# A change to a kernel

A Trainium2 kernel in raw Bass. Each change is traced through the code before it is run; then its result is given, and at the end why.

## The inputs

From the reference program:

~~~python
kernel_name = 'mk_adaln_d2_jaxref_r8_11a483'
~~~

The reference program's inputs, by name, type and shape:

~~~text
L0_attn_inputs: float32 [8, 1024, 128]
L0_attn_Wq: float32 [128, 32]
L0_attn_Wk: float32 [128, 32]
L0_attn_Wvdown: float32 [128, 32]
L0_attn_Wvup: float32 [32, 128]
L0_ffn_Wg: float32 [128, 128]
L0_ffn_bg: float32 [128]
L0_ffn_We: float32 [8, 128, 128]
L0_ffn_be: float32 [8, 128]
L0_c: float32 [8, 128]
L0_wmod: float32 [128, 768]
L1_attn_Wq: float32 [128, 128]
L1_attn_Wk: float32 [128, 128]
L1_attn_Wv: float32 [128, 128]
L1_attn_Wout: float32 [128, 128]
L1_attn_bout: float32 [128]
L1_ffn_W1: float32 [8, 512, 128]
L1_ffn_b1: float32 [8, 512]
L1_ffn_W2: float32 [8, 128, 512]
L1_ffn_b2: float32 [8, 128]
L1_c: float32 [8, 128]
L1_wmod: float32 [128, 768]
~~~

## The kernel

This version passes the check below. Parts that the changes do not touch are left out, as marked.

~~~python
import numpy as np
import concourse.bass as bass
import concourse.mybir as mybir
F32 = mybir.dt.float32
BF16 = mybir.dt.bfloat16
F16 = mybir.dt.float16
U32 = mybir.dt.uint32
ALU = mybir.AluOpType
ACT = mybir.ActivationFunctionType
AX = mybir.AxisListType
P = 128
B, N, C = 8, 1024, 128
T = N // P
D0 = 32
EXPERTS = 8
HEADS, DH = 16, 8
INTER = 512
KC = INTER // P
BANK = 512
# ... lines 20 to 24 left out
PARTS = 3
# ... lines 26 to 39 left out
GROUP = 1
GROUPS = HEADS // 2 // GROUP
SLOTS = 4
# ... lines 43 to 86 left out
BACK_LINE = [(0, ("sums_load",)), (6, ("sums",)), (2, ("sums_out",)), (3, ("sums_in",)), (5, ("numerators", 0)), (1, ("numerators", 1)),
             (2, ("wout_mm", 0)), (3, ("wout_mm", 1)), (1, ("stats_b", 0, 0)), (1, ("stats_b", 0, 1)), (1, ("stats_b", 1, 0)),
             (2, ("apply_b", 0)), (1, ("stats_b", 1, 1)), (1, ("apply_b", 1)), (1, ("x_wff",)), (3, ("channels_b", 0)), (2, ("ffn", 0)),
             (1, ("channels_b", 1)), (2, ("ffn", 1))]
STRAIGHT = (HEADS // 2 - 2, HEADS // 2 - 1)
LAST_BESIDE = [(-26, ("sums_load",)), (-22, ("sums",)), (-20, ("sums_out",)), (-19, ("sums_in",)), (-18, ("last_weights",)),
               (-13, ("last_sums", 0, 0)), (-12, ("last_sums", 0, 1)), (-11, ("spread", 0, 0)), (-10, ("spread", 0, 1)),
               (-9, ("numerators", 0)), (-8, ("last_wout", 0, 0)), (-8, ("numerators", 1)), (-6, ("last_wout", 0, 1)),
               (-4, ("wout_mm", 0)), (-2, ("wout_mm", 1))]
LAST_LINE = [("last_sums", 1, 0), ("last_sums", 1, 1), ("spread", 1, 0), ("spread", 1, 1), ("last_wout", 1, 0), ("stats_b", 0, 0), ("stats_b", 0, 1),
             ("last_wout", 1, 1), ("stats_b", 1, 0), ("stats_b", 1, 1), ("apply_b", 0), ("apply_b", 1), ("x_wff_half", 0),
             ("x_wff_half", 1), ("channels_b", 0), ("ffn", 0), ("channels_b", 1), ("ffn", 1)]
# ... lines 99 to 105 stand in the diff
FRONT_FROM, WEIGHTS_FROM, BACK_FROM, LOAD_BEFORE = -200, 90, 132, 11
SWITCH, LIGHT = 0.9, 5.1
def quarters(*stage):
    return [(*stage, half, part) for half in range(2) for part in range(2)]
def lay_out():
    at, filled, busy = {}, set(), {"dve": set(), "act": set()}
# ... lines 112 to 131 left out
        put(NM_LINE, pair, UNITS * (pair + 1) - 2 * LEAD)
    put(WEIGHTS_LINE, 0, WEIGHTS_FROM)
    put(BACK_LINE, 0, BACK_FROM)
    put(front_line(), 0, FRONT_FROM)
    for half in range(HALVES):
        put(half_line(half), 0, at["up", 0, half] + 1)
# ... lines 138 to 144 stand in the diff
softmax 0 2, scores 0 3 0, exp0 0 2, times_v 0 1, transpose_p 0 2 0, softmax 0 3, scores 0 4 0, exp0 0 3, sums0 0 0, scores 0 4 1, transpose_p 0 3 0,
transpose_p 0 3 1, scores 0 5 0, exp0 0 4, softmax 0 4, scores 0 5 1, times_v 0 2, times_v 0 3, transpose_p 0 4 0, transpose_p 0 4 1, softmax 0 5,
# ... lines 147 to 155 stand in the diff
transpose_p 1 0 0, parts 0 1 0, moe_a 0 7, moe 0 7, softmax 1 1, exp0 1 1, residual 0 1, v1 0 0, stats 0 2 1 0, times_v 1 0, stats 0 2 1 1,
scores 1 2 0, channels 0 2 1, transpose_p 1 1 0, qk1 0 0 1, apply 0 2 1, softmax 1 2, parts 0 0 1, qk1 0 1 1, scores 1 3 0, v1 0 1, exp0 1 2,
parts 0 1 1, transpose_p 1 2 0, times_v 1 1, sums0 1 0, exp0 1 3, scores 1 4 0, scores 1 4 1, transpose_p 1 3 0, transpose_p 1 3 1, softmax 1 3,
softmax 1 4, times_v 1 2, scores 1 5 0, exp0 1 4, scores 1 5 1, transpose_p 1 4 0, transpose_p 1 4 1, softmax 1 5"""
def make_plan():
    first = [(name, *map(int, at)) for name, *at in (words.split() for words in ALONE.split(","))]
# ... lines 162 to 197 left out
        for left, (cost, at) in best.items():
# ... lines 199 to 222 left out
        self.bank, self.filled, self.by, self.emptied, self.before = bank, filled, by, emptied, before
def side_table(first, plan, last):
    table, held, counts, filled = {}, {}, {"act": 0, "dve": 0}, 0
    steps = [s for at in sorted(plan) for s in plan[at]]
    for stages, banks in ((first, 2 * BUFFERS + 1), (steps, 1), (last, 2 * BUFFERS + 1)):
# ... lines 228 to 250 left out
    def wait_ge(self, sem, value):
        if value > self.waited.get(sem.name, 0):
            self.waited[sem.name] = value
            self.e.wait_ge(sem, value)
    def tally(self, instruction):
        instruction.then_inc(self.own, 1)
        self.count += 1
        return self.count
SEMAPHORES = """pe_own act_own dve_own pool_own
zero_column in_c in_qk in_first in_rest in_x0 in_x1 in_x2 in_x3 be3_in
# ... lines 261 to 267 stand in the diff
w12_in wout x_bias sums_in numer_in recip over_sums_out over_sums_in numer stats_b small_b xn_b x_wff last_zero last_weights out0 out1""".split()
def build(nc, ctx, x_in, Wq0, Wk0, Wvdown, Wvup, Wg, bg, We, be, c0, wmod0,
          Wq1, Wk1, Wv1, Wout, bout, W1, b1, W2, b2, c1, wmod1, consts, select, out):
    S = {name: ctx.enter_context(nc.semaphore(name)) for name in SEMAPHORES}
    first, plan, last = make_plan()
    values_at = value_table(plan)
    copied_at = {h: units[-1] // UNITS for h, units in values_at.items() if units and units[-1] % UNITS == UNITS - 1}
    side, before_steps = side_table(first, plan, last)
    unit_order, unit_at = unit_table()
    def sb(name, shape, dt=F32):
        return ctx.enter_context(nc.sbuf_tensor(name, shape, dt))
    pv_psum = ctx.enter_context(nc.psum_tensor("pv_psum", [P, BANK], F32))
# ... lines 280 to 283 left out
    ident, tril, iota8 = const_sb[:, 0:P], const_sb[:, P:2 * P], const_sb[:, 2 * P:]
    ident_bf = sb("ident_bf", [P, P], BF16)
    ident_half = sb("ident_half", [P, P], F16)
# ... lines 287 to 289 left out
    wg, we = sb("wg", [C, C]), sb("we", [C, EXPERTS, C])
    bg_rows, bout_rows = sb("bg_rows", [P, C]), sb("bout_rows", [P, C])
    be3 = sb("be3", [P, C], BF16)
    wT1 = sb("wT1", [P, 4, P])
    b1_nat, b1T, b2_sb = sb("b1_nat", [B * KC, P]), sb("b1T", [P, B * KC]), sb("b2_sb", [P, C])
    cT = sb("cT", [C, 2, B])
    modT = sb("modT", [C, 2, 4, B])
    qk_scale, over_scales, limits, most = sb("qk_scale", [P, 2, B]), sb("over_scales", [P, B]), sb("limits", [P, 3 * B + 2]), sb("most", [P, 2, B])
    mod_squares, w_squares = sb("mod_squares", [C, 2, B]), sb("w_squares", [C, 2])
    ones_column = sb("ones_column", [C, 1])
    gate_sb = sb("gate_sb", [P, 4, C])
    gates = [sb(f"gates{i}", [P, 4, C]) for i in range(3)]
    xs = [sb(f"x{i}", [P, T, C]) for i in range(4)]
    xn_f, hT_f = sb("xn_f", [P, T, C]), sb("hT_f", [C, N])
# ... lines 304 to 308 left out
    hT0, g0 = sb("hT0", [C, N]), sb("g0", [C, N])
    rest, q1_rest = sb("rest", [P, N]), sb("q1_rest", [P, N])
    v0 = sb("v0", [P, T, D0])
# ... lines 312 to 315 left out
    nm0, rs0, acc0, e0 = sb("nm0", [P, T]), sb("rs0", [P, T]), sb("acc0", [P, T]), sb("e0", [P, T])
# ... lines 317 to 321 left out
    onehot = sb("onehot", [P, T, PARTS, EXPERTS], BF16)
    onehotT = sb("onehotT", [P, N], BF16)
    masks = sb("masks", [C, EXPERTS, N], BF16)
    hm = [sb(f"hm{i}", [C, EXPERTS, P]) for i in range(2)]
# ... lines 326 to 336 left out
    nm, nm_r = sb("nm", [P, 2, T]), sb("nm_r", [P, 2, T])
# ... lines 338 to 341 left out
    last_weights = [hm[0][:, 2 * i:2 * i + 2, :] for i in range(2)]
# ... lines 343 to 350 left out
    w2T = sb("w2T", [P, KC, C])
# ... lines 352 to 358 left out
    wff = sb("wff", [C, 2, C])
# ... lines 360 to 386 left out
        at = unit_at[kind, n]
        before = unit_order[at - BUFFERS] if at >= BUFFERS else None
# ... lines 389 to 399 left out
    def store_parts(queue, b, w, half, some=slice(None)):
        cols = halves(half)[1]
        for r0, r1, part in PART_RUNS[w][some]:
            src = qk1_parts[w][:, part:part + r1 - r0, cols] if w else qk1_parts[w][:, part:part + 1, cols].broadcast_to([P, r1 - r0, BANK])
            dst = products_dram[b % 2, w, r0:r1, :, cols].rearrange("r p n -> p r n")
            queue.dma_start(dst, src).then_inc(S[f"parts{w}"], 16)
    def fetch_operands(queue, g, w):
        b, slot, p0 = g // GROUPS, g % SLOTS, (g % GROUPS) * GROUP
# ... lines 408 to 415 left out
    def tensor_program():
        e, pe = nc.tensor, Engine(nc.tensor, S["pe_own"])
        def empty(key):
            u = side[key]
            if u.before:
                pe.wait_ge(S["side_" + u.before.by], u.before.emptied)
            return psum[u.bank]
# ... lines 423 to 437 left out
        pe.wait_ge(S["in_c"], 48)
# ... lines 439 to 451 left out
        def gate_products():
# ... lines 453 to 457 left out
        def weights_natural():
            pe.wait_ge(S["in_rest"], 15 * 16)
            pe.wait_ge(S["gate"], 1)
            for j in range(4):
                m = e.transpose(pv_psum[:, j * P:(j + 1) * P], w_nat[:, j, :], ident)
            m.then_inc(S["w_transposed"], 1)
        def weights_late():
# ... lines 465 to 479 stand in the diff
            tiled(v, batch_row(b), gate_sb[:, :, :].rearrange("p j c -> p (j c)"), True, True).then_inc(S["side_filled"], 1)
        def transposes(v, xn, half):
            for j in range(4):
                m = e.transpose(v[:, j * P:(j + 1) * P], xn[:, 4 * half + j, :], ident)
            m.then_inc(S["side_filled"], 1)
        def channels(b, which, half):
            v = empty(("channels", b, which, half))
            pe.wait_ge(*norm("xn", b, which, half))
            transposes(v, xn_f if which else xn_attn, half)
        def g0_stage(b, half):
# ... lines 490 to 492 left out
            tiled(v, a0[:, :], hT0[:, halves(half)[1]], True, True).then_inc(S["side_filled"], 1)
        def v0_stage(b):
# ... lines 495 to 500 left out
        def scores(b, i, c):
# ... lines 502 to 505 left out
            tiled(v[:, 0:w], g0[:, i * P:(i + 1) * P], hT0[:, at:at + w], True, True).then_inc(S["side_filled"], 1)
        def transpose_p(b, i, c):
            v = empty(("transpose_p", b, i, c))
            pe.wait_ge(S["p0"], b * T + i + 1)
# ... lines 510 to 512 left out
        def times_v(b, i):
# ... lines 514 to 516 left out
            pe.wait_ge(S["later"], b + 1)
# ... lines 518 to 522 left out
        def up(b, half):
            v = empty(("up", b, half))
            emptied("times_v", b, 4 * half + 3)
            pe.wait_ge(S["up_weights"], b + 1)
            pe.wait_ge(S["low_zero"], 2)
            four(v, lambda j: low[:, 4 * half + j, :], wvub[:, :])
        def wg_stage(b, half):
# ... lines 530 to 532 left out
        def onehotT_stage(b, half):
            ohT = empty(("onehotT", b, half)).bitcast(BF16)
            pe.wait_ge(S[f"onehot{half}"], b + 1)
# ... lines 536 to 539 left out
        def moe_a(b, t):
# ... lines 541 to 544 left out
            pe.wait_ge(S["hm"], b * T + t + 1)
# ... lines 546 to 552 left out
        def qk1(b, w, half):
            v = empty(("qk1", b, w, half))
            emptied("channels", b, 2, half)
            tiled(v, wT1[:, w, :], hT_f[:, halves(half)[1]], True, True).then_inc(S["side_filled"], 1)
# ... lines 557 to 560 left out
        def nm_stage(pair):
            v = empty(("nm", pair)).bitcast(F16)[0:HALF_PARTS * 2 * T, 0:P]
            pe.wait_ge(S["nm_split"], pair + 1)
            pe.wait_ge(S["ident_half"], 1)
            e.transpose(v, nm_parts[:, :, :, :].rearrange("p h r i -> p (h r i)"), ident_half[:, :]).then_inc(S["side_filled"], 1)
# ... lines 566 to 576 left out
        def wff_stage(b):
# ... lines 578 to 580 left out
            tiled(v[:, C:2 * C], batch_row(b), b2_sb[:, :], False, True).then_inc(S["side_filled"], 1)
        def wout_mm(b, half):
            v = empty(("wout_mm", b, half))
            pe.wait_ge(S["numer"], 2 * b + half + 1)
            pe.wait_ge(S["wout"], b + 1)
            rows = heads_of(b)[1]
            four(v, lambda j: numer[rows, (4 * half + j) * P:(4 * half + j + 1) * P], woutb[rows, :])
        def last_sums(b, i, half):
# ... lines 589 to 594 left out
        def spread(b, i, half):
# ... lines 596 to 602 left out
        def last_wout(b, i, half):
            v = empty(("last_wout", b, i, half))
            emptied("spread", b, i, half)
            pe.wait_ge(S["last_weights"], 128)
            for part in range(2):
                for k in range(2):
                    at, j = half * QUARTER + k * P, 2 * part + k
                    m = tiled(v[:, j * C:(j + 1) * C], last_numer[i][:, at:at + P], last_weights[i][:, part, :], True, True)
            m.then_inc(S["side_filled"], 1)
        def channels_b(b, half):
            v = empty(("channels_b", b, half))
            pe.wait_ge(S["xn_b"], 2 * b + half + 1)
            transposes(v, xn_b, half)
        def ffn(b, half):
            v = empty(("ffn", b, half))
# ... lines 618 to 624 stand in the diff
            buffer, before = unit(kind, n)
            if before:
                pe.wait_ge(S[before[0] + "_done"], before[1] + 1)
            return buffer
        def max_scores(n):
            pair, i, half = n // (2 * T), n // 2 % T, n % 2
# ... lines 631 to 646 left out
        def values(n):
            pair, kb, half = n // (2 * T), n // 2 % T, n % 2
            b, hp = divmod(pair, HEADS // 2)
            if n % (2 * T) == 0:
                pe.wait_ge(S["pv_zero"], 1)
# ... lines 652 to 661 left out
        def keep_busy(count):
            pe.wait_ge(S["ident_bf"], 1)
            pe.wait_ge(S["zero_column"], 1)
            pe.wait_ge(S["pv_zero"], 1)
# ... lines 666 to 695 left out
    def scalar_program():
        e, act = nc.scalar, Engine(nc.scalar, S["act_own"])
        over_scale = [e.alloc_register(f"over_scale{b}") for b in range(B)]
        def filled(*key):
            act.wait_ge(S["side_filled"], side[key].filled)
            return psum[side[key].bank]
# ... lines 702 to 713 left out
        def weights_natural():
# ... lines 715 to 717 left out
        def weights_late():
            act.wait_ge(S["mod_mm1"], 1)
            e.copy(b1T[:, :], pv_psum[:, P:P + B * KC]).then_inc(S["b1T"], 1)
        early = {WEIGHTS_AT[0]: weights_natural, WEIGHTS_AT[1]: weights_late}
        def gates_stage(b):
# ... lines 723 to 728 left out
        def channels(b, which, half):
# ... lines 730 to 741 left out
        def g0_stage(b, half):
# ... lines 743 to 746 left out
        def v0_stage(b):
# ... lines 748 to 751 left out
        def times_v(b, i):
# ... lines 753 to 756 left out
        def scores(b, i, c):
# ... lines 758 to 779 left out
        def gating(b, half, part):
# ... lines 781 to 786 left out
        def onehotT_stage(b, half):
            v, cols = filled("onehotT", b, half), halves(half)[1]
            if b:
                act.wait_ge(S["side_filled"], side["moe", b - 1, 4 * half + 3].filled)
                act.wait_ge(S[f"masks_out{half}"], 16 * b)
            act.wait_ge(S["zero_rows"], 2)
            e.copy(onehotT[0:PARTS * EXPERTS, cols], v.bitcast(BF16)[0:PARTS * EXPERTS, 0:BANK]).then_inc(S["side_act"], 1)
        def moe(b, t):
# ... lines 795 to 797 left out
            e.activation(xn_f[:, t, :], v[:, 0:C], ACT.Relu, scale=gp[:, t:t + 1]).then_inc(S["side_act"], 1)
        def qk1(b, w, half):
            v, cols = filled("qk1", b, w, half), halves(half)[1]
            act.wait_ge(S["scales"], 1)
# ... lines 802 to 804 left out
            if w:
                act.wait_ge(S["side_filled"], side["channels", b, 2, half].filled)
# ... lines 807 to 809 left out
        def parts(b, w, half):
# ... lines 811 to 822 left out
        def w2T_stage(b):
            v = filled("w2T", b)
            if b:
                act.wait_ge(S["side_filled"], side["wff", b - 1].filled)
            e.copy(w2T[:, :, :].rearrange("p k c -> p (k c)"), v).then_inc(S["side_act"], 1)
        def channels_b(b, half):
            v = filled("channels_b", b, half)
            if b:
                act.wait_ge(S["side_filled"], side["ffn", b - 1, 1].filled)
            e.activation(hT_b[:, halves(half)[1]], v, ACT.Identity, scale=modT[:, 1, 3, b:b + 1], bias=modT[:, 1, 2, b:b + 1]).then_inc(S["side_act"], 1)
        stages = {"gates": gates_stage, "channels": channels, "g0": g0_stage, "v0": v0_stage, "times_v": times_v, "scores": scores, "exp0": exp0,
                  "transpose_p": transpose_p, "gating": gating, "onehotT": onehotT_stage, "moe": moe, "qk1": qk1, "parts": parts, "v1": v1_stage,
                  "nm": nm_stage, "w2T": w2T_stage, "channels_b": channels_b}
        def exps(n):
# ... lines 837 to 839 left out
            act.wait_ge(S["side_filled"], side["times_v", 0, T - 1].filled)
            e.activation(p_sb[n % KEPT][:, :, :], unit("exp", n)[0][:, :, :], ACT.Exp, scale=over_scale[n // (2 * PERIOD)]).then_inc(S["exp_done"], 1)
        def copy_values(pair):
# ... lines 843 to 845 left out
            if pair == PAIRS - 1:
                act.wait_ge(S["side_dve"], side["spread", B - 1, 0, 1].emptied)
            if pair < PAIRS - 1:
                e.copy(o_sb[:, :], pv_psum[:, :]).then_inc(S["pv_copied"], 1)
                return
            for half in range(HALVES):
                cols = slice(half * QUARTER, (half + 1) * QUARTER)
                e.copy(o_sb[:, cols], pv_psum[:, cols]).then_inc(S["pv_copied"], 1)
        for name, *at in first:
            if (name, *at) in early:
# ... lines 856 to 861 stand in the diff
            if 0 <= h < PAIRS * UNITS:
                exps(h)
            if h in copied_at:
                copy_values(copied_at[h])
            for name, *at in plan.get(h, ()):
                if name in stages:
                    stages[name](*at)
# ... lines 869 to 871 left out
    def vector_program():
        e, dve = nc.vector, Engine(nc.vector, S["dve_own"])
        def after(instruction):
            dve.wait_ge(dve.own, dve.tally(instruction))
        def filled(*key):
            dve.wait_ge(S["side_filled"], side[key].filled)
            return psum[side[key].bank]
# ... lines 879 to 904 left out
        def stats(b, which, half, part):
            if which == 0:
                dve.wait_ge(*loaded(b))
            if which == 1:
                dve.wait_ge(S["side_dve"], side["up", b, half].emptied)
# ... lines 910 to 913 left out
        def apply(b, which, half):
# ... lines 915 to 925 left out
        e.tensor_tensor(c_e[:, :, :], c_e[:, :, :], c_sb[:, :, :], op=ALU.mult).then_inc(S["c_silu"], 1)
        apply(0, 0, 0)
        def modulations(l, bank):
# ... lines 929 to 931 left out
            e.tensor_scalar(modT[:, l, 1::2, :], view[:, 1::2, :], 1.0, None, ALU.add).then_inc(S["mod"], 1)
        modulations(0, psum[5])
        apply(0, 0, 1)
        def gate_rows():
            e.tensor_copy(ident_bf[:, :], ident).then_inc(S["ident_bf"], 1)
            dve.wait_ge(S["gate_mm"], 1)
            gate_view = pv_psum[0:B, :].rearrange("p (j c) -> p j c", c=C)
            dve.wait_ge(S["zero_rows"], 4)
# ... lines 940 to 944 left out
            e.scalar_tensor_tensor(flat, sign2, -1.0, flat, ALU.add, ALU.mult).then_inc(S["gate"], 1)
            for v in v1:
                e.memset(v[:, :, :, DH:VW], 1.0).then_inc(S["v1_ones"], 1)
            dve.wait_ge(S["in_rest"], 15 * 16)
            after(e.tensor_copy(be_parts[:, 0, :], be_f[:, :]))
            after(e.tensor_tensor(be_r[:, :], be_f[:, :], be_parts[:, 0, :], op=ALU.subtract))
            after(e.tensor_copy(be_parts[:, 1, :], be_r[:, :]))
            e.tensor_tensor(be_parts[:, 2, :], be_r[:, :], be_parts[:, 1, :], op=ALU.subtract).then_inc(S["be_split"], 1)
# ... lines 953 to 968 stand in the diff
            e.reciprocal(over_scales[:, :], over_scales[:, :]).then_inc(S["scales"], 1)
        def parts(b, w, half):
            if b:
                return
            dve.wait_ge(S["side_act"], side["qk1", b, w, half].emptied)
            p, r = qk1_parts[w][:, :, halves(half)[1]], qk1_rest(w)[:, halves(half)[1]]
            e.tensor_tensor(p[:, 1, :], r, p[:, 0, :], op=ALU.subtract).then_inc(S[f"split{w}_{half}"], 1)
        def softmax(b, i):
            s, n = s0_of(b, i)[0], (i + 1) * P
            dve.wait_ge(S["masked"], b * T + i + 1)
            if b < ZERO_TEST_ON_DVE:
                dve.wait_ge(S["nm0"], b * T + i)
                after(e.tensor_scalar(rest[:, 0:n], s[:, P:P + n], 0.0, -NEG, ALU.is_equal, ALU.mult))
            e.tensor_tensor_reduce(out=s[:, P:P + n], in0=s[:, P:P + n], in1=rest[:, 0:n], scale=1.0, scalar=-NEG,
                                   op0=ALU.add, op1=ALU.min, accum_out=nm0[:, i:i + 1]).then_inc(S["nm0"], 1)
        def up(b, half):
            o, x, tiles = four(filled("up", b, half)), xs[b % 4], halves(half)[0]
# ... lines 986 to 990 left out
            m.then_inc(S["side_dve"], 1)
        def wg_stage(b, half):
            v = filled("wg", b, half)
            dve.wait_ge(S["side_filled"], side["channels", b, 1, half].filled)
            e.tensor_tensor(xn_f[:, halves(half)[0], :], four(v), bg_rows[:, :].unsqueeze(1).broadcast_to([P, 4, C]), op=ALU.add).then_inc(S["side_dve"], 1)
        def top(b, half, part):
            dve.wait_ge(S["side_dve"], side["wg", b, half].emptied)
            for t in two(half, part):
                m = e.max(top8[:, t, :], xn_f[:, t, :])
            m.then_inc(S[f"top{half}"], 1)
        def index(b, half, part):
            dve.wait_ge(S[f"top{half}"], 2 * b + part + 1)
            for t in two(half, part):
                m = e.max_index(idx8[:, t, :], top8[:, t, :], xn_f[:, t, :])
            m.then_inc(S[f"index{half}"], 1)
        def onehot_stage(b, half):
            tiles = halves(half)[0]
            dve.wait_ge(S[f"index{half}"], 2 * b + 2)
            after(e.tensor_scalar(eidx[:, tiles], idx8[:, tiles, 0], EXPERTS - 1, None, ALU.bitwise_and))
            after(e.tensor_copy(eidx_f[:, tiles], eidx[:, tiles]))
            if b:
                dve.wait_ge(S["side_filled"], side["onehotT", b - 1, half].filled)
            e.tensor_tensor(onehot[:, tiles, :, :], iota8.unsqueeze(1).unsqueeze(1).broadcast_to([P, 4, PARTS, EXPERTS]),
                            eidx_f[:, tiles].unsqueeze(2).unsqueeze(3).broadcast_to([P, 4, PARTS, EXPERTS]), op=ALU.is_equal).then_inc(S[f"onehot{half}"], 1)
        def over_gating(b, half):
# ... lines 1016 to 1018 left out
        def later(b):
            if b:
                return
            dve.wait_ge(S["side_act"], side["v0", b].emptied)
# ... lines 1023 to 1027 left out
            m.then_inc(S["later"], 1)
        def hm_stage(b, t):
            if b:
                return
            dve.wait_ge(S["side_act"], side["channels", b, 1, t // 4].emptied)
# ... lines 1033 to 1036 left out
            e.tensor_tensor(hm[t % 2][:, :, :], masks[:, :, cols], hT_f[:, cols].unsqueeze(1).broadcast_to([C, EXPERTS, P]),
                            op=ALU.mult).then_inc(S["hm"], 1)
        def residual(b, q):
# ... lines 1040 to 1044 left out
            e.tensor_tensor(x[:, tiles, :], x[:, tiles, :], xn_f[:, tiles, :], op=ALU.add).then_inc(S[f"x2_{q}"], 1)
        def maxima(pair):
            dve.wait_ge(S["max_done"], 2 * T * (pair + 1))
            dve.wait_ge(S["nm_split"], pair)
            e.tensor_reduce(nm[:, :, :], mx[pair % 2][:, :, :, :], axis=AX.X, op=ALU.max, negate=True).then_inc(S["nm"], 1)
        def wff_stage(b):
            v = filled("wff", b)
            dve.wait_ge(S["side_act"], side["gates", b].emptied)
            if b:
                dve.wait_ge(S["side_filled"], side["ffn", b - 1, 1].filled)
                dve.wait_ge(S["x_wff"], b)
            e.tensor_tensor(wff[:, :, :], v[:, 0:2 * C].rearrange("p (j c) -> p j c", c=C),
                            gates[b % 3][:, 3, :].unsqueeze(1).broadcast_to([P, 2, C]), op=ALU.mult).then_inc(S["side_dve"], 1)
# ... lines 1058 to 1061 left out
        def numerators(b, half):
# ... lines 1063 to 1067 left out
            e.tensor_tensor(numer[rows, cols], numer[rows, cols], over_sums[rows, cols], op=ALU.mult).then_inc(S["numer"], 1)
        def last_sums(b, i, half):
            v = filled("last_sums", b, i, half)
            dve.wait_ge(S["side_filled"], side["moe", b, T - 2].filled)
            e.reciprocal(last_over[:, i, half, :, :].rearrange("p k q -> p (k q)"), v[:, 0:8]).then_inc(S["side_dve"], 1)
        def spread(b, i, half):
            v, cols = filled("spread", b, i, half), slice(half * QUARTER, (half + 1) * QUARTER)
            dve.wait_ge(S["side_filled"], side["moe", b, T - 1].filled)
            e.tensor_tensor(last_numer[i][:, cols], o_sb[:, cols], v[:, 0:QUARTER], op=ALU.mult).then_inc(S["side_dve"], 1)
        def last_wout(b, i, half):
            v, x, tiles = filled("last_wout", b, i, half), xs[b % 4], halves(half)[0]
            dve.wait_ge(S["x_bias"], b + 1)
            dve.wait_ge(S["side_dve"], side["wout_mm", b, half].emptied if i else 0)
            e.tensor_tensor(x[:, tiles, :], four(v), x[:, tiles, :], op=ALU.add).then_inc(S["side_dve"], 1)
        def x_wff_half(b, half):
            x, tiles = xs[b % 4], halves(half)[0]
            dve.wait_ge(S["side_dve"], side["wff", b].emptied)
            dve.wait_ge(S["xn_b"], 2 * b + half + 1)
            after(e.tensor_tensor(x[:, tiles, :], x[:, tiles, :], wff[:, 1, :].unsqueeze(1).broadcast_to([P, 4, C]), op=ALU.add))
        def wout_mm(b, half):
            v, x, tiles = filled("wout_mm", b, half), xs[b % 4], halves(half)[0]
            dve.wait_ge(S["x_bias"], b + 1)
            e.tensor_tensor(x[:, tiles, :], four(v), x[:, tiles, :], op=ALU.add).then_inc(S["side_dve"], 1)
        def stats_b(b, half, part):
            dve.wait_ge(S["side_dve"], side[("wout_mm", b, half) if b < B - 1 else ("last_wout", b, 1, half)].emptied)
            norm_stats(xs[b % 4], st_b, mv_b, half, part, S["stats_b"])
        def apply_b(b, half):
            if b < B - 1:
                return
            dve.wait_ge(S["side_filled"], side["channels_b", b - 1, half].filled)
            norm_apply(xs[b % 4], xn_b, sm_b, half, (S["small_b"], 2 * b + half + 1), S["xn_b"])
        def ffn(b, half):
            v, x, tiles = filled("ffn", b, half), xs[b % 4], halves(half)[0]
# ... lines 1101 to 1107 stand in the diff
            pair, i, half = n // (2 * T), n // 2 % T, n % 2
            dve.wait_ge(S["max_filled"], n + 1)
            dve.wait_ge(S["nm"], pair - 1)
            e.tensor_reduce(mx[pair % 2][:, :, i, half], unit("max", n)[0][:, :, :], axis=AX.X, op=ALU.max).then_inc(S["max_done"], 1)
        for name, *at in first:
            if (name, *at) == GATE_AT:
# ... lines 1114 to 1123 stand in the diff
            if h + 2 * LEAD < PAIRS * UNITS:
                row_max(h + 2 * LEAD)
            for name, *at in plan.get(h, ()):
                if name in stages:
                    stages[name](*at)
        for name, *at in last:
            if name in stages:
                stages[name](*at)
    def gpsimd_program():
        e, pool = nc.gpsimd, Engine(nc.gpsimd, S["pool_own"])
        def after(instruction):
            pool.wait_ge(pool.own, pool.tally(instruction))
# ... lines 1136 to 1146 left out
        def stats(b, which, half, part):
# ... lines 1148 to 1150 left out
            pool.wait_ge(*norm("stats", b, which, half))
# ... lines 1152 to 1154 left out
        def apply(b, which, half):
            if b == 0:
                return
            if which == 0:
                pool.wait_ge(S["side_filled"], side["channels", b - 1, 0, half].filled)
# ... lines 1160 to 1167 left out
        def gates_stage(b):
            pool.wait_ge(S["side_act"], side["gates", b].emptied)
            pool.wait_ge(S["in_rest"], 15 * 16)
            if b:
                pool.wait_ge(S["side_filled"], side["up", b - 1, 1].filled)
            e.tensor_tensor(wvub[:, :], wvu[:, :], gates[b % 3][:, 0, :], op=ALU.mult).then_inc(S["up_weights"], 1)
        def sums0(b, half):
# ... lines 1175 to 1177 left out
            if b:
                pool.wait_ge(S["side_dve"], side["up", b - 1, half].emptied)
            after(e.tensor_tensor(rs0[:, tiles], e0[:, tiles], beyond[:, tiles], op=ALU.mult))
            e.tensor_tensor(rs0[:, tiles], rs0[:, tiles], acc0[:, tiles], op=ALU.add).then_inc(S[f"over_sums0_{half}"], 1)
        def parts(b, w, half):
# ... lines 1183 to 1185 left out
            pool.wait_ge(S[f"parts{w}"], 16 * STORES * b)
# ... lines 1187 to 1189 left out
        def later(b):
# ... lines 1191 to 1200 left out
        def scores(b, i, c):
# ... lines 1202 to 1214 left out
                e.tensor_scalar(rest[:, 0:n], s[:, P:P + n], 0.0, -NEG, ALU.is_equal, ALU.mult).then_inc(S["masked"], 1)
        def top(b, half, part):
# ... lines 1217 to 1219 left out
            pool.wait_ge(S[f"top{half}"], 2 * b + 2)
            e.tensor_scalar(ngmx[:, tiles], top8[:, tiles, 0], -1.0, 0.0, ALU.mult, ALU.add).then_inc(S[f"ngmx{half}"], 1)
        def hm_stage(b, t):
            if b == 0:
                return
            pool.wait_ge(S["side_act"], side["channels", b, 1, t // 4].emptied)
# ... lines 1226 to 1229 left out
            e.tensor_tensor(hm[t % 2][:, :, :], masks[:, :, cols], hT_f[:, cols].unsqueeze(1).broadcast_to([C, EXPERTS, P]),
                            op=ALU.mult).then_inc(S["hm"], 1)
        def residual(b, q):
# ... lines 1233 to 1237 left out
            e.tensor_tensor(x[:, tiles, :], x[:, tiles, :], xn_f[:, tiles, :], op=ALU.add).then_inc(S[f"x2_{q}"], 1)
        def nm_split(pair):
            pool.wait_ge(S["nm"], pair + 1)
            if pair:
                pool.wait_ge(S["side_filled"], side["nm", pair - 1].filled)
            e.tensor_scalar(nm_parts[:, :, 0, :], nm[:, :, :], 1.0 / UNIT_MAX, 0.0, ALU.mult, ALU.add)
            after(e.tensor_scalar(nm_r[:, :, :], nm[:, :, :], 1.0 / UNIT_MAX, 0.0, ALU.mult, ALU.add))
            e.tensor_tensor(nm_parts[:, :, 1, :], nm_r[:, :, :], nm_parts[:, :, 0, :], op=ALU.subtract).then_inc(S["nm_split"], 1)
        def wout_stage(b):
            gate = gates[b % 3]
            pool.wait_ge(S["side_act"], side["gates", b].emptied)
            pool.wait_ge(S["wT1"], 1)
            if b:
                pool.wait_ge(S["side_filled"], side["wout_mm", b - 1, 1].filled)
            e.tensor_tensor(woutb[:, :], wT1[:, 3, :], gate[:, 2, :], op=ALU.mult)
            e.tensor_tensor(boutb[:, :], bout_rows[:, :], gate[:, 2, :], op=ALU.mult).then_inc(S["wout"], 1)
        def x_bias(b):
            x = xs[b % 4]
            pool.wait_ge(S["wout"], b + 1)
            for half in range(HALVES):
                pool.wait_ge(*norm("xn", b, 2, half))
            e.tensor_tensor(x[:, :, :], x[:, :, :], rows(boutb[:, :]), op=ALU.add).then_inc(S["x_bias"], 1)
        def numerators(b, half):
# ... lines 1261 to 1265 left out
            e.tensor_tensor(numer[:, cols], numer[:, cols], over_sums[:, cols], op=ALU.mult).then_inc(S["numer"], 1)
        def last_weights_stage(b):
            pool.wait_ge(S["side_filled"], side["moe", b, T - 2].filled)
            e.memset(hm[0][:, 0:4, :], 0.0).then_inc(S["last_zero"], 1)
        def stats_b(b, half, part):
            if not part:
                return
            pool.wait_ge(S["stats_b"], 2 * b + half + 1)
            norm_small(mv_b, sm_b, half, S["small_b"])
        def apply_b(b, half):
            if b == B - 1:
                return
            pool.wait_ge(S["a0"], 1)
            if b:
                pool.wait_ge(S["side_filled"], side["channels_b", b - 1, half].filled)
            norm_apply(xs[b % 4], xn_b, sm_b, half, (S["small_b"], 2 * b + half + 1), S["xn_b"])
        def x_wff(b):
            x = xs[b % 4]
# ... lines 1284 to 1304 stand in the diff
            after(m)
            after(e.tensor_tensor(most[:, :, :], most[:, :, :], limits[:, 0:2 * B].rearrange("p (w b) -> p w b", b=B), op=ALU.add))
            after(e.tensor_scalar(most[:, :, :], most[:, :, :], 2.0 / OPERAND_MOST ** 2, 1e-30, ALU.mult, ALU.add))
# ... lines 1308 to 1318 stand in the diff
            for name, *at in plan.get(h, ()):
                if name in stages:
                    stages[name](*at)
        for name, *at in last:
            if name in stages:
                stages[name](*at)
    def sync_program():
# ... lines 1326 to 1331 left out
        for dst, src in ((c_sb[:, 0, :], c0), (c_sb[:, 1, :], c1), (const_sb[:, :], consts)):
            e.dma_start(dst, src).then_inc(S["in_c"], 16)
# ... lines 1334 to 1338 left out
        sp.wait_ge(S["zero_rows"], 3)
# ... lines 1340 to 1348 left out
        for j in range(PARTS):
            e.dma_start(be3[j * EXPERTS:(j + 1) * EXPERTS, :], be_parts[:, j, :]).then_inc(S["be3_in"], 16)
        def parts(b, w, half):
# ... lines 1352 to 1356 left out
        def masks_out(b, half):
            cols = halves(half)[1]
            sp.wait_ge(S["side_act"], side["onehotT", b, half].emptied)
            sp.wait_ge(S[f"masks_in{half}"], 16 * b)
            e.dma_start(masks_dram[:, cols], onehotT[0:EXPERTS, cols]).then_inc(S[f"masks_out{half}"], 16)
        def masks_load(b, half):
            cols = halves(half)[1]
            sp.wait_ge(S[f"masks_out{half}"], 16 * (b + 1))
            if b:
                sp.wait_ge(S["hm"], (b - 1) * T + 4 * half + 4)
            e.dma_start(masks[:, :, cols], masks_dram[:, cols].unsqueeze(0).broadcast_to([C, EXPERTS, BANK])).then_inc(S[f"masks_in{half}"], 16)
        def load_operands(g):
# ... lines 1369 to 1371 left out
            for w in range(2):
                sp.wait_ge(S[f"parts{w}"], 16 * STORES * (g // GROUPS + 1))
                fetch_operands(e, g, w)
        def nm_stage(pair):
            buf, slot, of = pair % 2, pair // GROUP % SLOTS, pair % GROUP
            sp.wait_ge(S["side_act"], side["nm", pair].emptied)
# ... lines 1378 to 1381 left out
        def last_weights_load(b):
            sp.wait_ge(S["wout"], b + 1)
# ... lines 1384 to 1429 left out
        def ffn(b, half):
# ... lines 1431 to 1435 left out
        stages = {"parts": parts, "masks_out": masks_out, "masks_load": masks_load, "nm": nm_stage, "load_w12": load_w12, "last_weights": last_weights_load, "sums_load": sums_load,
# ... lines 1437 to 1481 left out
~~~

## The check

Each version is built for the chip and then run in the instruction-level simulator with its race detector on. The run must end, and the outputs must be finite and agree with the reference within bounds. A version can fail by a data race, a semaphore race, a deadlock, NaN or inf, wrong values, a read of memory that it has not written, or a refusal by the build. The simulator fills memory that was never written with NaN and refuses most reads of bytes that still belong to an earlier tile.

## Change 1, to the kernel above

~~~diff
--- before.py
+++ after.py
@@ -99,7 +99,7 @@
 NM_LINE = [(0, ("maxima",)), (1, ("nm_split",)), (5, ("nm",))]
 EMPTIED_BY = {"gates": "act", "channels": "act", "g0": "act", "v0": "act", "scores": "act", "transpose_p": "act",
               "times_v": "act", "up": "dve", "wg": "dve", "onehotT": "act", "moe": "act", "qk1": "act", "v1": "act",
-              "w2T": "act", "wff": "dve", "last_sums": "dve", "spread": "dve", "wout_mm": "dve", "last_wout": "dve", "channels_b": "act", "ffn": "dve", "nm": "act"}
+              "w2T": "act", "wff": "dve", "last_sums": "dve", "spread": "dve", "wout_mm": "dve", "last_wout": "dve", "channels_b": "act", "ffn": "dve", "nm": "act", "limits": "dve"}
 ZERO_TEST_ON_DVE = 2
 ON_DVE = {"stats", "softmax", "up", "wg", "top", "index", "onehot", "over_gating", "wff", "wout_mm", "stats_b", "ffn", "maxima"}
 ON_ACT = {"exp0", "gating"} | {name for name, by in EMPTIED_BY.items() if by == "act"} - {"nm"}
@@ -138,7 +138,6 @@
     return at
 BUSY_AHEAD = {("channels", 0, 1, 1): 12, ("channels", 0, 2, 1): 10, "steps": 4, ("channels_b", B - 1, 0): 16, ("ffn", B - 1, 0): 2, ("ffn", B - 1, 1): 2}
 GATE_AT, WEIGHTS_AT = ("gates", 0), (("scores", 0, 4, 0), ("scores", 0, 6, 0))
-LIMITS_AT = (("scores", 0, 7, 1), ("softmax", 0, 7), ("onehot", 0, 0))
 ALONE = """
 apply 0 0 1, apply 0 0 0, channels 0 0 0, stats 0 0 1 0, g0 0 0, channels 0 0 1, stats 0 0 0 0, gates 0, g0 0 1, scores 0 0 0, stats 0 0 1 1, v0 0,
 scores 0 1 0, softmax 0 0, exp0 0 0, stats 0 0 0 1, softmax 0 1, transpose_p 0 0 0, later 0, scores 0 2 0, exp0 0 1, times_v 0 0, transpose_p 0 1 0,
@@ -147,9 +146,9 @@
 up 0 0, scores 0 6 0, exp0 0 5, stats 0 1 0 0, scores 0 6 1, times_v 0 4, stats 0 1 0 1, transpose_p 0 5 0, softmax 0 6, scores 0 7 0,
 transpose_p 0 5 1, exp0 0 6, scores 0 7 1, times_v 0 5, stats 1 0 0 0, transpose_p 0 6 0, channels 0 1 0, apply 0 1 0, softmax 0 7,
 transpose_p 0 6 1, exp0 0 7, sums0 0 1, wg 0 0, times_v 0 6, stats 1 0 0 1, transpose_p 0 7 0, top 0 0 0, stats 1 0 1 0, index 0 0 0,
-transpose_p 0 7 1, top 0 0 1, stats 1 0 1 1, times_v 0 7, index 0 0 1, onehot 0 0, gating 0 0 0, up 0 1, gating 0 0 1, stats 0 1 1 0, apply 1 0 0,
-stats 0 1 1 1, onehotT 0 0, masks_out 0 0, over_gating 0 0, channels 0 1 1, apply 0 1 1, hm 0 0, apply 1 0 1, channels 1 0 0, wg 0 1, top 0 1 0,
-top 0 1 1, g0 1 0, index 0 1 0, channels 1 0 1, index 0 1 1, hm 0 1, gating 0 1 0, moe_a 0 0, g0 1 1, onehotT 0 1, gating 0 1 1, onehot 0 1,
+transpose_p 0 7 1, top 0 0 1, stats 1 0 1 1, times_v 0 7, index 0 0 1, squares 0, onehot 0 0, gating 0 0 0, up 0 1, gating 0 0 1, stats 0 1 1 0, apply 1 0 0,
+stats 0 1 1 1, onehotT 0 0, masks_out 0 0, over_gating 0 0, channels 0 1 1, apply 0 1 1, hm 0 0, apply 1 0 1, channels 1 0 0, limits 0, wg 0 1, inverse 0, top 0 1 0,
+top 0 1 1, g0 1 0, index 0 1 0, channels 1 0 1, index 0 1 1, hm 0 1, gating 0 1 0, moe_a 0 0, g0 1 1, onehotT 0 1, powers 0, gating 0 1 1, onehot 0 1,
 masks_load 0 0, hm 0 2, hm 0 3, masks_out 0 1, over_gating 0 1, moe 0 0, moe_a 0 1, moe 0 1, masks_load 0 1, moe_a 0 2, v0 1, moe 0 2, moe_a 0 3,
 moe 0 3, gates 1, residual 0 0, hm 0 4, stats 0 2 0 0, scores 1 0 0, hm 0 5, stats 0 2 0 1, moe_a 0 4, softmax 1 0, moe 0 4, apply 0 2 0, hm 0 6,
 exp0 1 0, channels 0 2 0, moe_a 0 5, qk1 0 0 0, later 1, moe 0 5, hm 0 7, parts 0 0 0, moe_a 0 6, qk1 0 1 0, moe 0 6, scores 1 1 0,
@@ -261,7 +260,7 @@
 c_exp c_silu c_transposed cT mod_mm0 mod_mm1 mod gate_mm gate w0_transposed wqkT a0_mm a0 w_transposed wT1 b1T
 half_ready two_ones zero_rows low_zero v1_ones pv_zero be_split operands_set ident_bf
 side_filled side_act side_dve
-squares w_squares bounds limits powers scales ident_half up_weights sums0_0 sums0_1 over_sums0_0 over_sums0_1 stats0 stats1 small0 small1 xn0 xn1 stats_attn0 stats_attn1 small_attn0 small_attn1 xn_attn0 xn_attn1 split0_0 split0_1 split1_0 split1_1 later masked nm0 p0 top0 top1 ngmx0 ngmx1 index0 index1 onehot0 onehot1
+squares w_squares powers scales ident_half up_weights sums0_0 sums0_1 over_sums0_0 over_sums0_1 stats0 stats1 small0 small1 xn0 xn1 stats_attn0 stats_attn1 small_attn0 small_attn1 xn_attn0 xn_attn1 split0_0 split0_1 split1_0 split1_1 later masked nm0 p0 top0 top1 ngmx0 ngmx1 index0 index1 onehot0 onehot1
 masks_out0 masks_out1 masks_in0 masks_in1 hm gexp0 gexp1 gp0 gp1 x2_0 x2_1 parts0 parts1
 max_filled max_done exp_filled exp_done pv_done pv_copied attention_out operands0 operands1 operands2 operands3
 nm nm_split maxima0 maxima1
@@ -465,15 +464,7 @@
             pe.wait_ge(S["wT1"], 1)
             e.transpose(pv_psum[:, P:P + B * KC], b1_nat[:, :], ident[0:B * KC, 0:B * KC])
             modulations(1, pv_psum)
-        def limits_mm():
-            pe.wait_ge(S["squares"], 1)
-            pe.wait_ge(S["w_squares"], 1)
-            at = pv_psum[:, 2 * P:2 * P + 3 * B + 2]
-            for w in range(2):
-                e.matmul(at[:, w * B:(w + 1) * B], w_squares[:, w:w + 1].broadcast_to([C, P]), mod_squares[:, 1, :], start=True, stop=True)
-            e.matmul(at[:, 2 * B:3 * B], ones_column[:, :].broadcast_to([C, P]), mod_squares[:, 0, :], start=True, stop=True)
-            e.matmul(at[:, 3 * B:3 * B + 2], ones_column[:, :].broadcast_to([C, P]), w_squares[:, :], start=True, stop=True).then_inc(S["bounds"], 1)
-        early = {GATE_AT: gate_products, WEIGHTS_AT[0]: weights_natural, WEIGHTS_AT[1]: weights_late, LIMITS_AT[0]: limits_mm}
+        early = {GATE_AT: gate_products, WEIGHTS_AT[0]: weights_natural, WEIGHTS_AT[1]: weights_late}
         def gates_stage(b):
             v = empty(("gates", b))
             pe.wait_ge(S["gate"], 1)
@@ -618,7 +609,15 @@
             emptied("channels_b", b, half)
             emptied("wff", b)
             four(v, lambda j: hT_b[:, (4 * half + j) * P:(4 * half + j + 1) * P], wff[:, 0, :])
-        stages = {"gates": gates_stage, "channels": channels, "g0": g0_stage, "v0": v0_stage, "scores": scores, "transpose_p": transpose_p,
+        def limits(b):
+            at = empty(("limits", b))
+            pe.wait_ge(S["squares"], 1)
+            pe.wait_ge(S["w_squares"], 1)
+            for w in range(2):
+                e.matmul(at[:, w * B:(w + 1) * B], w_squares[:, w:w + 1].broadcast_to([C, P]), mod_squares[:, 1, :], start=True, stop=True)
+            e.matmul(at[:, 2 * B:3 * B], ones_column[:, :].broadcast_to([C, P]), mod_squares[:, 0, :], start=True, stop=True)
+            e.matmul(at[:, 3 * B:3 * B + 2], ones_column[:, :].broadcast_to([C, P]), w_squares[:, :], start=True, stop=True).then_inc(S["side_filled"], 1)
+        stages = {"gates": gates_stage, "limits": limits, "channels": channels, "g0": g0_stage, "v0": v0_stage, "scores": scores, "transpose_p": transpose_p,
                   "times_v": times_v, "up": up, "wg": wg_stage, "onehotT": onehotT_stage, "moe_a": moe_a, "moe": moe,
                   "qk1": qk1, "v1": v1_stage, "nm": nm_stage, "w2T": w2T_stage, "wff_a": wff_a, "wff": wff_stage, "wout_mm": wout_mm, "last_sums": last_sums, "spread": spread, "last_wout": last_wout, "channels_b": channels_b, "ffn": ffn}
         def buffer_of(kind, n):
@@ -856,6 +855,7 @@
                 early[name, *at]()
             if name in stages:
                 stages[name](*at)
+        act.wait_ge(S["scales"], 1)
         for b in range(B):
             e.reg_load(over_scale[b], over_scales[0:1, b:b + 1].bitcast(U32))
         for h in range(-2 * LEAD, PAIRS * UNITS + 2):
@@ -953,16 +953,16 @@
         def weights_late():
             dve.wait_ge(S["b1T"], 1)
             modulations(1, pv_psum)
+            dve.wait_ge(S["mod"], 2)
+            e.memset(pv_psum[:, :], 0.0).then_inc(S["pv_zero"], 1)
+        def squares(b):
             dve.wait_ge(S["wT1"], 1)
-            squares = rest[:, 0:2 * P].rearrange("p (w d) -> p w d", d=P)
-            after(e.tensor_tensor(squares, wT1[:, 0:2, :], wT1[:, 0:2, :], op=ALU.mult))
-            e.tensor_reduce(w_squares[:, :], squares, axis=AX.X, op=ALU.add).then_inc(S["w_squares"], 1)
-        def limits_out():
-            dve.wait_ge(S["bounds"], 1)
-            e.tensor_copy(limits[:, :], pv_psum[:, 2 * P:2 * P + 3 * B + 2]).then_inc(S["limits"], 1)
-            dve.wait_ge(S["limits"], 1)
-            e.memset(pv_psum[:, :], 0.0).then_inc(S["pv_zero"], 1)
-        def powers():
+            squared = xn_f[:, 4:6, :]
+            after(e.tensor_tensor(squared, wT1[:, 0:2, :], wT1[:, 0:2, :], op=ALU.mult))
+            e.tensor_reduce(w_squares[:, :], squared, axis=AX.X, op=ALU.add).then_inc(S["w_squares"], 1)
+        def limits_stage(b):
+            e.tensor_copy(limits[:, :], filled("limits", b)[:, 0:3 * B + 2]).then_inc(S["side_dve"], 1)
+        def powers(b):
             dve.wait_ge(S["powers"], 1)
             after(e.tensor_scalar(qk_scale[:, :, :].bitcast(U32), most[:, :, :].bitcast(U32), EXPONENT, None, ALU.bitwise_and))
             after(e.tensor_tensor(over_scales[:, :], qk_scale[:, 0, :], qk_scale[:, 1, :], op=ALU.mult))
@@ -1101,7 +1101,7 @@
             if b < B - 1:
                 dve.wait_ge(S["x_wff"], b + 1)
             e.tensor_tensor(x[:, tiles, :], four(v), x[:, tiles, :], op=ALU.add).then_inc(S["side_dve"], 1)
-        stages = {"stats": stats, "apply": apply, "parts": parts, "softmax": softmax, "up": up, "wg": wg_stage,
+        stages = {"squares": squares, "limits": limits_stage, "powers": powers, "stats": stats, "apply": apply, "parts": parts, "softmax": softmax, "up": up, "wg": wg_stage,
                   "top": top, "index": index, "onehot": onehot_stage, "over_gating": over_gating, "maxima": maxima, "later": later, "hm": hm_stage, "residual": residual, "wff": wff_stage,
                   "sums": sums_stage, "numerators": numerators, "wout_mm": wout_mm, "last_sums": last_sums, "spread": spread, "last_wout": last_wout, "stats_b": stats_b, "apply_b": apply_b, "x_wff_half": x_wff_half, "ffn": ffn}
         def row_max(n):
@@ -1114,10 +1114,6 @@
                 gate_rows()
             if (name, *at) == WEIGHTS_AT[1]:
                 weights_late()
-            if (name, *at) == LIMITS_AT[1]:
-                limits_out()
-            if (name, *at) == LIMITS_AT[2]:
-                powers()
             if name in stages and (name, *at) not in (*quarters("stats", 0, 0), ("apply", 0, 0, 0), ("apply", 0, 0, 1)):
                 stages[name](*at)
         for h in range(-2 * LEAD, PAIRS * UNITS + 2):
@@ -1284,21 +1280,14 @@
             pool.wait_ge(S["side_dve"], side["wff", b].emptied)
             pool.wait_ge(S["xn_b"], 2 * b + 2)
             e.tensor_tensor(x[:, :, :], x[:, :, :], rows(wff[:, 1, :]), op=ALU.add).then_inc(S["x_wff"], 1)
-        stages = {"gates": gates_stage, "sums0": sums0, "stats": stats, "apply": apply, "parts": parts, "later": later, "scores": scores,
-                  "top": top, "hm": hm_stage, "residual": residual, "nm_split": nm_split, "last_weights": last_weights_stage, "wout": wout_stage, "x_bias": x_bias, "numerators": numerators,
-                  "stats_b": stats_b, "apply_b": apply_b, "x_wff": x_wff}
-        for v in (be3[:, :], onehotT[:, :], b2_sb[:, :], gate_sb[:, :, :]):
-            e.memset(v, 0.0).then_inc(S["zero_rows"], 1)
-        pool.wait_ge(S["in_c"], 48)
-        e.tensor_scalar(ident_half[:, :], ident, 1.0, 0.0, ALU.mult, ALU.add).then_inc(S["ident_half"], 1)
-        def mod_squared():
+        def squares(b):
             pool.wait_ge(S["mod"], 2)
             pool.wait_ge(S["zero_column"], 1)
             e.tensor_tensor(mod_squares[:, 0, :], modT[:, 1, 0, :], modT[:, 1, 0, :], op=ALU.mult)
             after(e.tensor_tensor(mod_squares[:, 1, :], modT[:, 1, 1, :], modT[:, 1, 1, :], op=ALU.mult))
             e.tensor_scalar(mod_squares[:, 1, :], mod_squares[:, 1, :], float(C), 0.0, ALU.mult, ALU.add).then_inc(S["squares"], 1)
-        def inverse_limits():
-            pool.wait_ge(S["limits"], 1)
+        def inverse(b):
+            pool.wait_ge(S["side_dve"], side["limits", b].emptied)
             pool.wait_ge(S["half_ready"], 1)
             for w in range(2):
                 m = e.tensor_scalar(most[:, w, :], limits[:, 2 * B:3 * B], limits[:, 3 * B + w:3 * B + w + 1], 0.0, ALU.mult, ALU.add)
@@ -1308,11 +1297,14 @@
             for w in range(2):
                 m = e.tensor_tensor(most[:, w, :], most[:, w, :], minus_half[:, :], op=ALU.pow)
             m.then_inc(S["powers"], 1)
+        stages = {"squares": squares, "inverse": inverse, "gates": gates_stage, "sums0": sums0, "stats": stats, "apply": apply, "parts": parts, "later": later, "scores": scores,
+                  "top": top, "hm": hm_stage, "residual": residual, "nm_split": nm_split, "last_weights": last_weights_stage, "wout": wout_stage, "x_bias": x_bias, "numerators": numerators,
+                  "stats_b": stats_b, "apply_b": apply_b, "x_wff": x_wff}
+        for v in (be3[:, :], onehotT[:, :], b2_sb[:, :], gate_sb[:, :, :]):
+            e.memset(v, 0.0).then_inc(S["zero_rows"], 1)
+        pool.wait_ge(S["in_c"], 48)
+        e.tensor_scalar(ident_half[:, :], ident, 1.0, 0.0, ALU.mult, ALU.add).then_inc(S["ident_half"], 1)
         for name, *at in first:
-            if (name, *at) == LIMITS_AT[0]:
-                mod_squared()
-            if (name, *at) == LIMITS_AT[1]:
-                inverse_limits()
             if name in stages and (name, *at) not in quarters("stats", 0, 0):
                 stages[name](*at)
         for h in range(-2 * LEAD, PAIRS * UNITS + 2):
~~~

### Trace

1. The hunks in order.
 - `EMPTIED_BY` gains `"limits": "dve"`, so the limits product becomes a side tile in a bank chosen by `side_table`.
 - `LIMITS_AT` goes. `ALONE` gains `squares 0`, `limits 0`, `inverse 0`, `powers 0`.
 - Semaphores `bounds` and `limits` go.
 - PE: `limits_mm` on `pv_psum[:, 256:282]` becomes stage `limits(b)` on a side bank, columns 0:26, incrementing `side_filled`.
 - ACT: a wait on `scales` before the `reg_load` loop.
 - DVE: `weights_late` now zeroes `pv_psum`. `squares` uses `xn_f[:, 4:6, :]` as scratch where `rest[:, 0:256]` served. `limits_stage` copies the side bank into `limits` and increments `side_dve`. `powers` becomes a stage.
 - Pool: `mod_squared` becomes `squares` and `inverse_limits` becomes `inverse`. The `stages` table moves below them; the zeroing and `ident_half` follow it unchanged.

2. The side-tile count. PE runs `e.matmul(...).then_inc(S["side_filled"], 1)` only on the fourth matmul, so the tile adds one, like the other fills. DVE adds one to `side_dve`. The counter code of `side_table` is left out, but its `counts` is keyed by "act" and "dve", and an entry "dve" in `EMPTIED_BY` is the form that `wg` and `up` use. The key is `("limits", 0)` in `empty`, `filled` and `side["limits", b]` alike. Each engine follows the one list `first`, so increments come in table order.

3. Could the four matmuls disturb one another in the bank? Each has `start=True, stop=True`: columns 0:8, 8:16, 16:24 and 24:26. The Trainium skill's PSUM page says `first_mm` clears bits over the bank, not data. No group accumulates, so earlier columns keep their values. The copy reads `[:, 0:3 * B + 2]`, which is 0:26, all written on 128 partitions because both stationary operands are broadcast to `[C, P]`. `limits` is `[P, 3*B+2]`, also 26 columns. PE issues matmuls that complete in program order, so the increment on the last covers the four.

4. Bank neighbours. `empty(("limits", b))` waits for `u.before.emptied` of the earlier tenant on `side_<by>`. The next tenant waits on `side_dve` reaching the DVE copy. A bank conflict between the PE write and the DVE read is closed by `dve.wait_ge(S["side_filled"], side[key].filled)`.

5. Can the list order deadlock? In `ALONE`: `index 0 0 1, squares 0, onehot 0 0, ... channels 1 0 0, limits 0, wg 0 1, inverse 0, ... onehotT 0 1, powers 0`. DVE `squares` waits `wT1`, from ACT's early weights stage at `scores 0 4 0`. Pool `squares` waits `mod` 2, from DVE at `scores 0 6 0`. PE `limits` waits `squares` and `w_squares`, both at an earlier item. DVE `limits` waits the PE fill of the same item. Pool `inverse` waits that DVE copy, one item before `wg 0 1`. DVE `powers` waits semaphore `powers`, given by `inverse`. ACT's `qk1 0 0 0` waits `scales` and stands well after. Every wait points backward or within an item, so no cycle appears.

6. The scratch `xn_f[:, 4:6, :]`. Does live data sit there? Half 1 of `xn_f` for batch 0 is filled by `apply 0 1 1`, which follows `squares 0`. DVE performs it, since Pool's `apply` has `if b == 0: return`. `wg 0 0` wrote `halves(0)`, tiles 0:4, and `top`/`index` of half 0 read only those. The attention norm uses `xn_attn`: `xn_f if which else xn_attn`. `moe` and `wg 0 1` write half 1 later. Nothing printed holds data in tiles 4:6 at that point. Whether a left-out alias lies over `xn_f` cannot be read.

7. Order around the scratch on DVE. The multiply is in `after(...)`, so the reduce waits for its completion on `dve_own`; the same-engine read is safe. The later overwrite by `apply 0 1 1` comes after `onehot 0 0`, whose `after(e.tensor_scalar(eidx...))` waits for a later DVE instruction, and the Trainium skill calls the VectorE queue strict FIFO. Shapes: `squared` is `[P, 2, 128]`, `wT1[:, 0:2, :]` is `[P, 2, 128]`, and the reduce gives `[P, 2]` for `w_squares` `[C, 2]`. `wT1` has all four columns blocks from one semaphore, as before.

8. The earlier memset of `pv_psum`. Who still uses the bank? ACT's copy of columns 128:160 is closed by `dve.wait_ge(S["b1T"], 1)`. The DVE readers in `modulations(1, pv_psum)` are closed by `dve.wait_ge(S["mod"], 2)`: `modulations(0, ...)` gives 1 and this call 2. ACT's read of the transposed weights precedes PE's `pe.wait_ge(S["wT1"], 1)` in `weights_late`. The gate product was read by DVE itself before `S["gate"]`, which PE waited for. The PE writers in `weights_late` precede `mod_mm1`, which ACT waited for before `b1T`. The later limits writer no longer touches this bank, so no writer falls between memset and `keep_busy`, which waits `pv_zero`.

9. Written bits of `pv_psum`. The last `first_mm` there before the memset is now in the `weights_late` matmuls instead of the limits ones, so the set columns differ at the memset. The bank is zero after the memset, and the skill says accumulating onto zero and overwriting give the same answer. `values` waits `pv_zero`; its flags are left out, but zeros make the written bits indifferent for the first pair.

10. Removed waits. DVE loses `wT1` in `weights_late` (now in `squares`), `bounds` and `limits`. The old `limits` wait ordered the `pv_psum` memset after the limits copy from that bank; that copy has left the bank. Pool loses `limits` in favour of `side_dve`, raised by the copy itself. Pool's `zero_column` and `half_ready` waits stay in the moved bodies.

11. Names. In `tensor_program` the function `limits` hides the SBUF tensor, but its body uses only `at`, `w_squares`, `ones_column`, `mod_squares`. In DVE the function is `limits_stage`, so `limits[:, :]` stays the tensor. Pool's `squares` and `inverse` hide nothing they use. The `powers` function and `S["powers"]` are distinct. ACT, SP and the others skip the new names through `if name in stages` where that line is printed.

12. `over_scales` for ACT's `reg_load`: `act.wait_ge(S["scales"], 1)` now stands directly ahead, and `qk1` had waited it already. The wrapper drops the repeat. GpSimd touches no PSUM: `inverse` reads `limits` in SBUF.

13. Does `make_plan` accept the new names? Its middle is left out. The parse `(name, *map(int, at))` accepts `squares 0`. The rest is not readable.

14. Weighing. No printed line gives a fault. The riskiest new access is the `xn_f[:, 4:6, :]` scratch, closed by the `after` wait in `onehot 0 0`, which stands before batch 0's `apply 0 1 1` on the same engine; next is the early memset, closed by the `b1T` and `mod` waits. Residual risk lies in unseen aliases and in table code. The forecast is that it passes.

Verdict before the run: it passes the check (chance of passing: 83 in 100).

### Result

The version passed the check. It also gave the right result on a Trainium2 chip.

## Why change 1 passed

A near version deadlocked:

~~~text
DeadlockException: Deadlock detected!
simulate(): machine quiescent with 33 timeline(s) still parked — deadlock:
  core 0 I-17597: parked on SemWait { wait: SyncWait { sync_type: semaphore, id: 139, ant_name: Some("side_filled"), wait_mode: sem_ge_imm, wait_value: Some(45), wait_reg: None }, receive_overhead_ns: 8 }
  core 0 I-22416: parked on SemWait { wait: SyncWait { sync_type: semaphore, id: 139, ant_name: Some("side_filled"), wait_mode: sem_ge_imm, wait_value: Some(46), wait_reg: None }, receive_overhead_ns: 7 }
[cut]
~~~

From that version to this one:

~~~diff
--- before.py
+++ after.py
@@ -148,5 +148,5 @@
 transpose_p 0 6 1, exp0 0 7, sums0 0 1, wg 0 0, times_v 0 6, stats 1 0 0 1, transpose_p 0 7 0, top 0 0 0, stats 1 0 1 0, index 0 0 0,
 transpose_p 0 7 1, top 0 0 1, stats 1 0 1 1, times_v 0 7, index 0 0 1, squares 0, onehot 0 0, gating 0 0 0, up 0 1, gating 0 0 1, stats 0 1 1 0, apply 1 0 0,
-stats 0 1 1 1, onehotT 0 0, masks_out 0 0, over_gating 0 0, channels 0 1 1, limits 0, inverse 0, apply 0 1 1, hm 0 0, apply 1 0 1, channels 1 0 0, wg 0 1, top 0 1 0,
+stats 0 1 1 1, onehotT 0 0, masks_out 0 0, over_gating 0 0, channels 0 1 1, apply 0 1 1, hm 0 0, apply 1 0 1, channels 1 0 0, limits 0, wg 0 1, inverse 0, top 0 1 0,
 top 0 1 1, g0 1 0, index 0 1 0, channels 1 0 1, index 0 1 1, hm 0 1, gating 0 1 0, moe_a 0 0, g0 1 1, onehotT 0 1, powers 0, gating 0 1 1, onehot 0 1,
 masks_load 0 0, hm 0 2, hm 0 3, masks_out 0 1, over_gating 0 1, moe 0 0, moe_a 0 1, moe 0 1, masks_load 0 1, moe_a 0 2, v0 1, moe 0 2, moe_a 0 3,
~~~

The decisive place is where `limits 0` stands in `ALONE`. Each engine takes that list in order. PE `channels` runs `pe.wait_ge(*norm("xn", b, which, half))` before its transposes, and the list puts `channels 0 1 1` ahead of `apply 0 1 1`, so PE waits there for a later item. Pool's `apply` returns at `if b == 0:`, so that apply is DVE's; its body is left out.

In the near version `limits 0` stood between the two. DVE reached `limits_stage` and waited in `filled("limits", b)`. PE fills that tile only after `channels 0 1 1`, which needs the apply queued behind DVE's wait. The two engines wait on each other.

The message shows `side_filled` waits for 45 and 46. Likely ACT waits for the `channels 0 1 1` fill and DVE for the next, `limits`; it names neither engine.

The passing line reads `channels 0 1 1, apply 0 1 1, hm 0 0, apply 1 0 1, channels 1 0 0, limits 0, wg 0 1, inverse 0`. DVE issues the apply first, so PE gets through to `limits`. `inverse 0` still follows the copy that it waits for.

The rule comes from the code: an engine must not wait for a fill that PE queues behind a wait on that engine's own later work.

The trace in hindsight. Step 5 decided it, by tracing the list order, but its closing reason is false. "Every wait points backward or within an item": PE at `channels 0 1 1` waits for `apply 0 1 1`, the next item in the list. That forward wait makes the position of `limits 0` matter, and the trace did not test it; step 6 names `apply 0 1 1` only for the scratch.

Step 8 relied partly on left-out lines of `weights_natural`, and step 13 on the unseen middle of `make_plan`. The pass settles, for the simulator, the doubts about aliases over `xn_f` and about the table code. The separate chip run gave the right result.

To carry over. When a stage is added to a list that several engines each follow in order, look for items listed before the one that produces their input, and check that the new consumer does not wait, ahead of that producer on the same engine, for a fill queued behind them.
